# A change to a kernel

A Trainium2 kernel in raw Bass. Each change is traced through the code before it is run; then its result is given, and at the end why.

## The inputs

From the reference program:

~~~python
kernel_name = 'mk_vit_tower_postln_d1_tok_img1024_r4_ba3360'
~~~

The reference program's inputs, by name, type and shape:

~~~text
x: float32 [32, 3, 96, 96]
L0_tok_W: float32 [256, 768]
L0_tok_b: float32 [256]
L0_attn_bv_q: float32 [16, 16]
L0_attn_bv_k: float32 [16, 16]
L0_attn_bv_v: float32 [16, 16]
L0_ffn_gate_w: float32 [8, 256]
L0_ffn_gate_b: float32 [8]
L0_ffn_w1: float32 [8, 256, 352]
L0_ffn_b1: float32 [8, 352]
L0_ffn_w3: float32 [8, 256, 352]
L0_ffn_b3: float32 [8, 352]
L0_ffn_w2: float32 [8, 352, 256]
L0_ffn_b2: float32 [8, 256]
L0_ffn_sw1: float32 [256, 352]
L0_ffn_sb1: float32 [352]
L0_ffn_sw3: float32 [256, 352]
L0_ffn_sb3: float32 [352]
L0_ffn_sw2: float32 [352, 256]
L0_ffn_sb2: float32 [256]
~~~

## The kernel

This version passes the check below. Parts that the changes do not touch are left out, as marked.

~~~python
from contextlib import ExitStack
import concourse.bass as bass
from concourse import mybir
F32 = mybir.dt.float32
BF16 = mybir.dt.bfloat16
F32R = mybir.dt.float32r
I32 = mybir.dt.int32
ALU = mybir.AluOpType
ACT = mybir.ActivationFunctionType
AX = mybir.AxisListType
P = 128
EPS = 1e-5
MASKED = -1e30
def vit_layer(nc, patches_T, tok_wT, tok_b, bq, bk, bv_row, gate_wT, gate_b,
              w1, b1, w3, b3, w2, b2, sw1, sw3, sb13_T, sw2, sb2, out):
    K_IN, TOK = patches_T.shape
    D = tok_wT.shape[1]
    IMG = 36
    KC = K_IN // P
    C = D // P
# ... lines 21 to 33 stand in the diff
    HALVES = [(0, KC // 2), (KC // 2, KC)]
    NT = TOK // P
    TOP = 2
    DT = 3
    R = (TOP * TOK - E) // P + E
# ... lines 39 to 44 left out
    h1_dram = nc.dram_tensor("h1_rows", (TOK, D), F32).ap()
    y_dram = nc.dram_tensor("y_rows", (TOP * TOK + R * P, D), F32).ap()
    with ExitStack() as ctx:
        def sb(name, shape, dt=F32):
            return ctx.enter_context(nc.sbuf_tensor(name, shape, dt))
        def sem(name):
            return ctx.enter_context(nc.semaphore(name))
        with ExitStack() as early:
            def split(name, width):
                return early.enter_context(nc.sbuf_tensor(name, [P, KC, width], F32R))
            w_hi, w_lo = split("w_hi", D), split("w_lo", D)
            patch_hi = [split(f"patch_hi{i}", CH) for i in range(2)]
# ... lines 57 to 63 stand in the diff
        rank = sb("rank", [P, NT, E])
        hot = sb("hot", [P, TOP, NT, E])
# ... lines 66 to 68 left out
        work = sb("work", [P, 6 * HID])
        hidT = sb("hidT", [P, 2, NHC, P])
# ... lines 71 to 79 stand in the diff
        part = sb("part", [P, 1], I32)
        part_f = sb("part_f", [P, 1])
        head_i = sb("head_i", [P, 1], I32)
        head_f = sb("head_f", [P, 1])
        own_head = sb("own_head", [P, HPC])
# ... lines 85 to 89 left out
        eps = sb("eps", [P, 1])
        neg_one = sb("neg_one", [P, 1])
# ... lines 92 to 110 stand in the diff
        xg = gath[:, 0:2 * D].rearrange("p (u d) -> p u d", u=2)
        hsT = gath[:, TOP * NT * D:TOP * NT * D + 2 * NHC * GT].rearrange("p (u m t) -> p u m t", u=2, m=NHC)
        yg = gath[:, 0:TOP * NT * D].rearrange("p (t k d) -> p t k d", t=NT, k=TOP)
        QN = C * HPC * TT
        AN = NH * TT
        VN = NH * 32
        BN = max(2 * (QN + AN + VN), E * H2 + NE * D)
# ... lines 118 to 126 stand in the diff
        mv = sb("mv", [P, 2, 2])
        var_eps = sb("var_eps", [P, 2, 1])
# ... lines 129 to 179 left out
        ps_lo = ctx.enter_context(nc.psum_tensor("ps_lo", [P, 4, 512], F32))
        ps_hi = ctx.enter_context(nc.psum_tensor("ps_hi", [P, 4, 512], F32))
        slice_loaded = [sem(f"slice_loaded{i}") for i in range(len(SLICES))]
        small_loaded = sem("small_loaded")
        patch_loaded = [sem(f"patch_loaded{n}") for n in range(len(CHUNKS))]
# ... lines 185 to 194 left out
        lo_ready = sem("lo_ready")
        pool_lo_ready = sem("pool_lo_ready")
# ... lines 197 to 204 stand in the diff
        av_done = sem("av_done")
        zT_ready = sem("zT_ready")
# ... lines 207 to 212 left out
        h1_stored = sem("h1_stored")
# ... lines 214 to 263 left out
            return t if t < SF else t + R
        LOOP0 = 4
# ... lines 266 to 271 stand in the diff
        def y_bank(t):
            return ps_hi[:, 0 if t % 2 == 1 and t != SF - 1 else 3, 0:D]
        def routed_y_bank(r):
            return ps_hi[:, 0 if isinstance(r, int) and r == R - 1 else 3, 0:D]
        def sum_of(t):
            if t < DT:
                return acc[:, t, :]
            banks = [ps_hi[:, 2]] + [ps_lo[:, i] for i in (2, 3, 0, 1)] + [ps_hi[:, 1]]
            return banks[t - DT][:, 0:D]
        def small_inputs():
            return [(bias_d[:, :], tok_b), (qk[:, 0, :], bq), (qk[:, 1, :], bk),
                    (vrow[:, :], bv_row.partition_broadcast(P)),
# ... lines 284 to 287 left out
        def _(sp):
            s, m = CHUNKS[0]
            for i, (a, b) in enumerate(SLICES):
                sp.dma_start(wT[:, a:b, :],
                             tok_wT[a * P:b * P, :].rearrange("(k p) d -> p k d", p=P)).then_inc(slice_loaded[i], 16)
                sp.dma_start(patch[:, a:b, s:s + m], patches_T[a * P:b * P, s:s + m].rearrange(
                    "(k p) t -> p k t", p=P)).then_inc(slice_loaded[i], 16)
            for n, (s, m) in list(enumerate(CHUNKS))[1:]:
                sp.dma_start(patch[:, :, s:s + m],
                             patches_T[:, s:s + m].rearrange("(k p) t -> p k t", p=P)).then_inc(patch_loaded[n], 16)
                if n == 1:
                    for dst, src in small_inputs():
                        sp.dma_start(dst, src).then_inc(small_loaded, 16)
            full_rows = (HID // P) * P
            sp.dma_start(sb13[:, :, :], sb13_T).then_inc(sbias_loaded, 16)
            for e, (a, c, d) in [(SH, (sw1, sw3, sw2))] + [(e, (w1[e], w3[e], w2[e])) for e in range(E)]:
                for i, w in enumerate((a, c)):
                    sp.dma_start(w13[:, :, e * H2 + i * HID:e * H2 + (i + 1) * HID],
                                 w.rearrange("(c p) n -> p c n", p=P)).then_inc(weights_loaded, 16)
                sp.dma_start(w2s[:, 0:HID // P, e * D:(e + 1) * D],
                             d[0:full_rows, :].rearrange("(c p) n -> p c n", p=P)).then_inc(weights_loaded, 16)
                sp.dma_start(w2s[0:HID - full_rows, NHC - 1, e * D:(e + 1) * D],
                             d[full_rows:HID, :]).then_inc(weights_loaded, 16)
            with sp.Fori(0, NA - 1) as t:
# ... lines 312 to 318 stand in the diff
            sp.wait_ge(h1tr_done, NA)
            sp.dma_start(resid[:, 0:NT, :], h1_dram.rearrange("(t p) d -> p t d", p=P)).then_inc(resid_loaded, 16)
            for i, b in enumerate((b1, b3)):
                sp.dma_start(b13[:, 0:E * H2].rearrange("p (e x) -> p e x", e=E)[:, :, i * HID:(i + 1) * HID],
                             b.partition_broadcast(P)).then_inc(rbias_loaded, 16)
            sp.dma_start(b2b[:, 0:E * D].rearrange("p (e x) -> p e x", e=E),
                         b2.partition_broadcast(P)).then_inc(rbias_loaded, 16)
            sp.wait_ge(y_stored[0], 16 * ((R + 1) // 2))
            sp.wait_ge(y_stored[1], 16 * (R // 2))
            for t in range(NT):
                sp.dma_start(yg[:, t, :, :], y_dram[TOP * t * P:TOP * (t + 1) * P, :].rearrange(
                    "(p k) d -> p k d", k=TOP)).then_inc(yg_loaded[t], 16)
            for i, (a, b) in enumerate(BATCHES):
                sp.wait_ge(final_ready[i], b - a)
                sp.dma_start(out[a * P:b * P, :].rearrange("(t p) d -> p t d", p=P),
                             acc[:, a:b, :]).then_inc(out_stored, 16)
            sp.wait_ge(out_stored, 16 * len(BATCHES))
        @block.gpsimd
        def _(pool):
            chain = [0]
            def link(ins):
                chain[0] += 1
                ins.then_inc(pool_chain, 1)
                pool.wait_ge(pool_chain, chain[0])
            nc.gpsimd.memset(half_neg[:, :], -0.5)
            nc.gpsimd.memset(eps[:, :], EPS)
# ... lines 345 to 351 stand in the diff
            nc.gpsimd.affine_select(out=before[:, :], in_=ones_f[:, :], compare_op=ALU.is_gt, fill=0.0, base=0,
                                    pattern=[[1, P]], channel_multiplier=-1)
# ... lines 354 to 365 stand in the diff
            nc.gpsimd.tensor_copy(iota_b[:, :], iota_row[:, :])
            link(nc.gpsimd.tensor_copy(part_f[:, :], part[:, :]))
            nc.gpsimd.memset(sel[:, NT, :], 0.0).then_inc(consts_ready, 1)
            def inverse_deviation(t, u, rows):
                pool.wait_ge(mv_ready, t + 1)
                nc.gpsimd.tensor_tensor(var_eps[0:rows, u, :], mv[0:rows, u, 1:2], eps[0:rows, :],
                                        ALU.add).then_inc(vareps_ready, 1)
                pool.wait_ge(vareps_ready, t + 1)
                nc.gpsimd.tensor_tensor(rstd[0:rows, u, :], var_eps[0:rows, u, :], half_neg[0:rows, :],
                                        ALU.pow).then_inc(rstd_ready, 1)
# ... lines 376 to 383 stand in the diff
                pool.wait_ge(hi_ready, split_count(n, 1))
# ... lines 385 to 394 stand in the diff
                r = resid[:, g * GRP:(g + 1) * GRP, :]
                nc.gpsimd.tensor_tensor(r, r, b2b[:, SH * D:(SH + 1) * D].unsqueeze(1).broadcast_to([P, GRP, D]),
                                        ALU.add).then_inc(resid_ready, 1)
            def gather(r):
# ... lines 399 to 401 left out
                nc.gpsimd.indirect_dma_start(
                    out=xg[:, r % 2, :], out_offset=None, in_=h1_dram,
                    in_offset=bass.IndirectOffsetOnAxis(ap=idx[:, r:r + 1], axis=0),
                ).then_inc(xg_loaded[r % 2], 16)
            def scatter(r):
                pool.wait_ge(y_ready, SF + r + 1)
                nc.gpsimd.indirect_dma_start(
                    out=y_dram, out_offset=bass.IndirectOffsetOnAxis(ap=dest[:, r:r + 1], axis=0),
# ... lines 410 to 413 left out
            nc.gpsimd.tensor_tensor(ids[:, :, 0:R], in_tile,
                                    part_f[:, :].unsqueeze(1).broadcast_to([P, TOP * NT, R]), ALU.mult)
            for k in range(TOP):
                nc.gpsimd.tensor_tensor(ids[:, k * NT:(k + 1) * NT, R:2 * R], in_tile[:, k * NT:(k + 1) * NT, :],
                                        iota_f[:, 0:NT].unsqueeze(2).broadcast_to([P, NT, R]), ALU.mult)
            nc.gpsimd.tensor_copy(ids[:, NT:2 * NT, 2 * R:3 * R], in_tile[:, NT:2 * NT, :]).then_inc(ids_ready, 1)
            pool.wait_ge(h1_stored, 16 * NA)
# ... lines 421 to 429 left out
            for i, (a, b) in enumerate(BATCHES):
                pool.wait_ge(mv2_ready, b)
                nc.gpsimd.tensor_tensor(var_eps2[:, a:b], mv2[:, a:b, 1], eps[:, :].broadcast_to([P, b - a]),
                                        ALU.add).then_inc(vareps2_ready, 1)
                pool.wait_ge(vareps2_ready, i + 1)
                nc.gpsimd.tensor_tensor(rstd2[:, a:b], var_eps2[:, a:b], half_neg[:, :].broadcast_to([P, b - a]),
                                        ALU.pow).then_inc(rstd2_ready, 1)
                pool.wait_ge(rstd2_ready, i + 1)
                nc.gpsimd.tensor_tensor(nmr2[:, a:b], mv2[:, a:b, 0], rstd2[:, a:b],
                                        ALU.mult).then_inc(nmr2_ready, 1)
                pool.wait_ge(nmr2_ready, 2 * i + 1)
                nc.gpsimd.tensor_tensor(nmr2[:, a:b], nmr2[:, a:b], neg_one[:, :].broadcast_to([P, b - a]),
                                        ALU.mult).then_inc(nmr2_ready, 1)
        @block.scalar
        def _(act):
            def keep_hT(n):
# ... lines 446 to 462 stand in the diff
                nc.scalar.activation(h1T[:, :, bass.ds(t * TT, rows)],
                                     ps_hi[:, 3, 0:C * rows].rearrange("p (c t) -> p c t", c=C),
                                     ACT.Copy).then_inc(h1T_ready, 1)
# ... lines 466 to 470 left out
            for n, (s, m) in list(enumerate(CHUNKS))[1:]:
                act.wait_ge(patch_loaded[n], 16)
                for i, (a, b) in enumerate(HALVES):
                    if n >= 2:
                        act.wait_ge(*((half_done, n - 1) if i == 0 else (embed_done, C * (n - 1))))
                    nc.scalar.activation(patch_hi[n % 2][:, a:b, 0:m], patch[:, a:b, s:s + m],
# ... lines 477 to 495 stand in the diff
                rows, u, m = HC[i % NHC][1], bank_pair(i), i % NHC
                act.wait_ge(sup_done, i + 1)
# ... lines 498 to 502 left out
                nc.scalar.activation(sup1[0:rows, u, :], ps_lo[0:rows, 2 * u, 0:GT], ACT.Identity,
# ... lines 504 to 510 left out
                                     ACT.Silu).then_inc(shid_ready, 1)
            act.wait_ge(sbias_loaded, 16)
# ... lines 513 to 519 stand in the diff
            shared_silu(1)
            for i in range(2, UF):
                shared_up1(i)
                shared_silu(i)
            def keep_xT(r, u):
                act.wait_ge(xtr_done, r + 1)
                if not isinstance(r, int) or r >= 2:
                    act.wait_ge(mm1_done, r - 1)
                nc.scalar.activation(xT[:, u, :], ps_hi[:, 0, 0:C * P], ACT.Copy).then_inc(xT_ready, 1)
            def silu(r, u):
                act.wait_ge(gated_ready, r + 1)
                if not isinstance(r, int) or r >= 2:
                    act.wait_ge(htr_done, r - 1)
                nc.scalar.activation(hid[:, u, :], gated[:, u, :], ACT.Silu).then_inc(hid_ready, 1)
            def keep_hidT(r, u):
                act.wait_ge(htr_done, r + 1)
                if not isinstance(r, int) or r >= 2:
                    act.wait_ge(mm2_done, SF + r - 1)
                nc.scalar.activation(hidT[:, u, 0:NHC - 1, :], ps_hi[:, 1, 0:(NHC - 1) * P], ACT.Copy)
                rows = HC[-1][1]
                nc.scalar.activation(hidT[0:rows, u, NHC - 1, :], ps_hi[0:rows, 1, (NHC - 1) * P:NHC * P],
                                     ACT.Copy).then_inc(hidT_ready, 1)
            def step(r, u):
                if not isinstance(r, int) or r + 1 < R:
                    keep_xT(r + 1, 1 - u)
                if not isinstance(r, int) or r >= 1:
# ... lines 546 to 574 left out
        def _(dve):
            chain = [0]
            def link(ins):
                chain[0] += 1
                ins.then_inc(dve_chain, 1)
                dve.wait_ge(dve_chain, chain[0])
# ... lines 581 to 584 left out
            def rest_of_chunk(n):
                s, m = CHUNKS[n]
# ... lines 587 to 600 left out
            v.tensor_scalar(own_head[:, :], iota_f[:, 0:HPC], head_f[:, :], None, ALU.is_equal)
            v.tensor_scalar(full[:, :], iota_f[:, 0:NT], float(P), None, ALU.mult)
# ... lines 603 to 606 left out
            v.tensor_scalar(vs[:, 0, :], vrow[:, :], 0.0, None, ALU.is_gt)
            link(v.tensor_scalar(vs[:, 1, :], vrow[:, :], 0.0, None, ALU.is_lt))
            link(v.tensor_tensor(sgn[:, 4:6, :], sgn[:, 0:2, :], sgn[:, 2:4, :], ALU.subtract))
            link(v.tensor_tensor(sgn_v[:, :], vs[:, 0, :], vs[:, 1, :], ALU.subtract))
# ... lines 611 to 625 stand in the diff
                dve.wait_ge(tr_done, t + 1)
                if not isinstance(t, int) or t >= 2:
                    dve.wait_ge(av_done, t - 1)
                heads = vt[u][0:rows, :].rearrange("p (h x) -> p h x", x=64)
                for j in range(2):
                    last = v.tensor_tensor(heads[:, :, 48 * j:48 * j + HD],
                                           ps_hi[0:rows, 2, 0:D].rearrange("p (h j x) -> p h j x", j=2, x=HD)[:, :, j, :],
                                           sgn_v[0:rows, :].rearrange("p (h j x) -> p h j x", j=2, x=HD)[:, :, j, :],
                                           ALU.mult)
                last.then_inc(v_ready, 1)
            def residual(t, u, rows):
# ... lines 637 to 645 stand in the diff
                dve.wait_ge(consts_ready, 1)
                dve.wait_ge(stats_ready, t + 1)
                v.bn_aggr(mv[0:rows, u, :], stats[0:rows, u, :]).then_inc(mv_ready, 1)
            def normalise(t, u, rows):
                dve.wait_ge(rstd_ready, t + 1)
# ... lines 651 to 682 stand in the diff
                link(v.tensor_reduce(lmax[:, :], lgp, AX.X, ALU.max))
                v.tensor_tensor(lg[:, :, :], lgp, lmax[:, :].unsqueeze(2).broadcast_to([P, NT, E]),
                                ALU.subtract).then_inc(shifted_ready, 1)
                dve.wait_ge(exp_done, 1)
                link(v.tensor_reduce(lsum[:, :], lex[:, :, :], AX.X, ALU.add))
                link(v.reciprocal(lrec[:, :], lsum[:, :]))
                link(v.tensor_tensor(probs[:, :, :], lex[:, :, :], lrec[:, :].unsqueeze(2).broadcast_to([P, NT, E]),
                                     ALU.mult))
                link(v.tensor_tensor(biased[:, :, :], probs[:, :, :], gb[:, :].unsqueeze(1).broadcast_to([P, NT, E]),
                                     ALU.add))
            def compare():
                other = biased[:, :, :].unsqueeze(2).broadcast_to([P, NT, E, E])
                own = biased[:, :, :].unsqueeze(3).broadcast_to([P, NT, E, E])
                v.tensor_tensor(pair_a[:, :, :, :], other, own, ALU.is_gt)
                link(v.tensor_tensor(pair_b[:, :, :, :], other, own, ALU.is_equal))
            def select():
                link(v.tensor_tensor(pair_b[:, :, :, :], pair_b[:, :, :, :],
                                     tri_i[:, :, :].unsqueeze(1).broadcast_to([P, NT, E, E]), ALU.mult))
                link(v.tensor_tensor(pair_a[:, :, :, :], pair_a[:, :, :, :], pair_b[:, :, :, :], ALU.add))
                link(v.tensor_reduce(rank[:, :, :], pair_a[:, :, :, :], AX.X, ALU.add))
# ... lines 703 to 706 left out
                link(v.tensor_tensor(tmp[:, :, :, :], hot[:, :, :, :],
                                     probs[:, :, :].unsqueeze(1).broadcast_to([P, TOP, NT, E]), ALU.mult))
                v.tensor_reduce(rw[:, :, :], tmp[:, :, :, :], AX.X, ALU.add).then_inc(rw_ready, 1)
            def gate(r, u):
                e = dve.value_load(eid[0:1, bass.ds(r, 1)], min_val=0, max_val=E - 1)
                dve.wait_ge(mm1_done, r + 1)
                if not isinstance(r, int) or r >= 1:
                    dve.wait_ge(gated_ready, r)
                for i, (dst, done) in enumerate(((up1, up1_ready), (up3, up3_ready))):
                    v.tensor_tensor(dst, ps_lo[:, u * 2 + i, 0:HID], b13[:, bass.ds(e * H2 + i * HID, HID)],
                                    ALU.add).then_inc(done, 1)
# ... lines 718 to 723 left out
                v.tensor_tensor(gated[:, u, :], up1, up3, ALU.mult).then_inc(gated_ready, 1)
            def keep_y(r, u):
                dve.wait_ge(mm2_done, SF + r + 1)
                e = dve.value_load(eid[0:1, bass.ds(r, 1)], min_val=0, max_val=E - 1)
                if not isinstance(r, int) or r >= 2:
                    dve.wait_ge(y_stored[u], r // 2 * 16 if isinstance(r, int) else (r - u) * 8)
                v.tensor_tensor(yb[:, u, :], routed_y_bank(r), b2b[:, bass.ds(e * D, D)],
                                ALU.add).then_inc(y_ready, 1)
            def shared_gate(i):
# ... lines 733 to 739 left out
                v.scalar_tensor_tensor(out=sgated[0:rows, u, :], in0=ps_lo[0:rows, 2 * u + 1, 0:GT],
                                       scalar=sb13[0:rows, 1, m:m + 1], in1=sup1[0:rows, u, :],
                                       op0=ALU.add, op1=ALU.mult).then_inc(sgated_ready, 1)
            def keep_shared(t):
                dve.wait_ge(mm2_done, shared_place(t) + 1)
                dve.wait_ge(resid_ready, t // GRP + 1)
                v.tensor_tensor(acc[:, t, :], y_bank(t), resid[:, t, :], ALU.add).then_inc(y_ready, 1)
# ... lines 747 to 750 left out
            def find_slots():
# ... lines 752 to 765 left out
                link(v.tensor_reduce(slot_f[:, :, :], tmp[:, :, :, :], AX.X, ALU.add))
# ... lines 767 to 771 left out
                v.tensor_tensor(in_tile, iota_b[:, 0:R].unsqueeze(1).broadcast_to([P, TOP * NT, R]),
                                hi_b[:, :].unsqueeze(2).broadcast_to([P, TOP * NT, R]),
                                ALU.is_equal).then_inc(in_tile_ready, 1)
            def find_experts():
                link(v.tensor_tensor(tend[:, :], tstart[:, :], ntile[:, :], ALU.add))
                link(v.tensor_tensor(cmp_e[:, :, :], iota_f[:, 0:R].unsqueeze(2).broadcast_to([P, R, E]),
                                     tend[:, :].unsqueeze(1).broadcast_to([P, R, E]), ALU.is_ge))
                link(v.tensor_reduce(eid_f[:, :], cmp_e[:, :, :], AX.X, ALU.add))
                link(v.tensor_scalar(eid_c[:, :], eid_f[:, :], float(E - 1), None, ALU.min))
                v.tensor_copy(eid[:, :], eid_c[:, :]).then_inc(eid_ready, 1)
            def positions(k):
                last = v.tensor_tensor(at_pos[:, k * NT:(k + 1) * NT, :],
                                       iota_b[:, :].unsqueeze(1).broadcast_to([P, NT, P]),
                                       lo_b[:, k * NT:(k + 1) * NT].unsqueeze(2).broadcast_to([P, NT, P]),
# ... lines 786 to 788 left out
            def find_tokens():
                dve.wait_ge(index_done, 1)
                link(v.tensor_copy(idx_f[:, :], ps_hi[:, 2, 0:4 * R]))
                link(v.scalar_tensor_tensor(out=idx_f[:, 0:R], in0=idx_f[:, R:2 * R], scalar=float(P),
                                            in1=idx_f[:, 0:R], op0=ALU.mult, op1=ALU.add))
                dve.wait_ge(spare_ready, 1)
                v.tensor_copy(idx[:, :], idx_f[:, 0:R]).then_inc(idx_ready, 1)
            def find_rows():
                link(v.scalar_tensor_tensor(out=dest_f[:, :], in0=idx_f[:, 0:R], scalar=float(TOP),
                                            in1=idx_f[:, 2 * R:3 * R], op0=ALU.mult, op1=ALU.add))
                link(v.tensor_tensor(dest_f[:, :], dest_f[:, :], spare[:, :], ALU.subtract))
                link(v.tensor_tensor(dest_f[:, :], dest_f[:, :], idx_f[:, 3 * R:4 * R], ALU.mult))
                link(v.tensor_tensor(dest_f[:, :], dest_f[:, :], spare[:, :], ALU.add))
# ... lines 802 to 808 stand in the diff
            shared_gate(2)
            select()
# ... lines 811 to 832 left out
            with dve.Fori(LOOP0, LOOP1 - 1, 2) as r:
# ... lines 834 to 843 left out
            def combine(t):
                dve.wait_ge(yg_loaded[t], 16)
                dve.wait_ge(y_ready, shared_place(t) + 1)
                for k, done in enumerate((mix0_ready, mix_ready)):
                    v.scalar_tensor_tensor(out=acc[:, t, :], in0=yg[:, t, k, :], scalar=rw[:, k, t:t + 1],
                                           in1=acc[:, t, :], op0=ALU.mult, op1=ALU.add).then_inc(done, 1)
# ... lines 850 to 856 left out
            def finish(i):
                dve.wait_ge(rstd2_ready, i + 1)
                for t in range(NT - 2, NT):
                    v.tensor_scalar(acc[:, t, :], sum_of(t), mv2[:, t, 0:1], rstd2[:, t:t + 1],
                                    ALU.subtract, ALU.mult).then_inc(final_ready[i], 1)
# ... lines 862 to 870 left out
        def _(pe):
            mm = nc.tensor.matmul
            def embed(n):
                s, m = CHUNKS[n]
                if n >= 2:
                    pe.wait_ge(hT_ready, C * (n - 1))
                for i, (a, b) in enumerate(SLICES if n == 0 else HALVES):
# ... lines 878 to 882 left out
                    for c in range(C):
                        for k in range(a, b):
                            ws = [w[:, k, c * P:(c + 1) * P] for w in (w_hi, w_lo)]
                            ps = [x[n % 2][:, k, 0:m] for x in (patch_hi, patch_lo)]
                            for j, (x, y) in enumerate(((1, 0), (0, 0), (0, 1))):
                                last = mm(ps_hi[:, (n % 2) * C + c, 0:m], ws[x], ps[y],
                                          start=(k == 0 and j == 0), stop=(k == KC - 1 and j == 2))
                        if b == KC:
                            last.then_inc(embed_done, 1)
# ... lines 892 to 929 stand in the diff
                pe.wait_ge(zT_ready, t + 1)
                if t >= 1:
                    pe.wait_ge(h1_ready, t)
                for c in range(C):
                    last = nc.tensor.transpose(ps_hi[0:rows, 1, c * P:(c + 1) * P],
                                               zT[:, u, c * rows:(c + 1) * rows], ident[:, :])
                last.then_inc(ztr_done, 1)
            def h1_transpose(t, rows):
                pe.wait_ge(h1_ready, t + 1)
                if not isinstance(t, int) or t >= 1:
                    pe.wait_ge(h1T_ready, t)
                for c in range(C):
                    last = nc.tensor.transpose(ps_hi[:, 3, c * rows:(c + 1) * rows],
                                               htok[0:rows, bass.ds(t, 1), c * P:(c + 1) * P], ident[0:rows, 0:rows])
                last.then_inc(h1tr_done, 1)
            def logits(t):
                pe.wait_ge(h1T_ready, t + 1)
                lo, hi = t * TT // P, (TOK if t == NA - 1 else (t + 1) * TT) // P
                for k in range(lo, hi):
                    for c in range(C):
                        last = mm(ps_hi[:, 2, D + k * E:D + (k + 1) * E], h1T[:, c, k * P:(k + 1) * P], gwT[:, c, :],
# ... lines 951 to 953 left out
            def x_transpose(r, u):
                if isinstance(r, int) and r == 0:
                    pe.wait_ge(y_ready, SF - 2)
                pe.wait_ge(xg_loaded[u], 16 * (r // 2 + 1) if isinstance(r, int) else (r - u + 2) * 8)
                if not isinstance(r, int) or r >= 1:
                    pe.wait_ge(xT_ready, r)
                for c in range(C):
                    last = nc.tensor.transpose(ps_hi[:, 0, c * P:(c + 1) * P],
                                               xg[:, u, c * P:(c + 1) * P], ident[:, :])
                last.then_inc(xtr_done, 1)
            def up(r, u):
                e = pe.value_load(eid[0:1, bass.ds(r, 1)], min_val=0, max_val=E - 1)
# ... lines 966 to 970 left out
                for i in range(2):
                    for c in range(C):
                        last = mm(ps_lo[:, u * 2 + i, 0:HID], xT[:, u, c * P:(c + 1) * P],
                                  w13[:, c, bass.ds(e * H2 + i * HID, HID)], start=(c == 0), stop=(c == C - 1))
                last.then_inc(mm1_done, 1)
            def hid_transpose(r, u):
                pe.wait_ge(hid_ready, r + 1)
                if not isinstance(r, int) or r >= 1:
                    pe.wait_ge(hidT_ready, r)
                for j, (s, m) in enumerate(HC):
                    last = nc.tensor.transpose(ps_hi[0:m, 1, j * P:(j + 1) * P], hid[:, u, s:s + m], ident[:, :])
                last.then_inc(htr_done, 1)
            def down(r, u):
                e = pe.value_load(eid[0:1, bass.ds(r, 1)], min_val=0, max_val=E - 1)
                pe.wait_ge(hidT_ready, r + 1)
                if isinstance(r, int) and r == R - 1:
# ... lines 987 to 989 left out
                for j, (s, m) in enumerate(HC):
                    last = mm(routed_y_bank(r), hidT[0:m, u, j, :], w2s[0:m, j, bass.ds(e * D, D)],
                              start=(j == 0), stop=(j == NHC - 1))
                last.then_inc(mm2_done, 1)
            def step(r, u):
                up(r, u)
                if not isinstance(r, int) or r + 1 < R:
                    x_transpose(r + 1, 1 - u)
                if not isinstance(r, int) or r >= 1:
                    hid_transpose(r - 1, 1 - u)
                if not isinstance(r, int) or r >= 2:
                    down(r - 2, u)
            def shared_up(i, halves=(0, 1)):
# ... lines 1003 to 1009 stand in the diff
                    pe.wait_ge(gated_ready, R - 1 + i - UF)
                for j in halves:
                    at = SH * H2 + j * HID + s
                    for c in range(C):
                        last = mm(ps_lo[0:rows, 2 * u + j, 0:GT], w13[:, c, at:at + rows],
# ... lines 1015 to 1017 left out
            def shared_down(t):
# ... lines 1019 to 1022 left out
                elif t == 1:
                    pe.wait_ge(zT_ready, NA)
# ... lines 1025 to 1032 left out
                for j, (s, m) in enumerate(HC):
                    last = mm(y_bank(t), hsT[0:m, g % 2, j, x:x + P], w2s[0:m, j, SH * D:(SH + 1) * D],
                              start=(j == 0), stop=(j == NHC - 1))
                last.then_inc(mm2_done, 1)
            def prefix():
                pe.wait_ge(sel_ready, 1)
                mm(ps_hi[:, 2, 0:(NT + 1) * E], before[:, :], sel[:, :, :], start=True, stop=False)
                for t in range(NT):
                    last = mm(ps_hi[:, 2, (t + 1) * E:(NT + 1) * E].rearrange("p (t e) -> p t e", e=E), ones_bf[:, :],
                              sel[:, t, :].unsqueeze(1).broadcast_to([P, NT - t, E]), start=False, stop=(t == NT - 1))
                last.then_inc(prefix_done, 1)
            def slot_tokens():
                pe.wait_ge(at_pos_ready, 1)
                pe.wait_ge(ids_ready, 1)
                for i in range(TOP * NT):
                    last = mm(ps_hi[:, 2, 0:4 * R], at_pos[:, i, :], ids[:, i, :], start=(i == 0),
                              stop=(i == TOP * NT - 1))
# ... lines 1050 to 1056 stand in the diff
            scores(1, TT)
            pe.wait_ge(hT_ready, C * len(CHUNKS))
            to_tokens(0, TT)
            for t in range(NA):
# ... lines 1061 to 1070 left out
                if t >= 1:
                    z_transpose(t - 1, (t - 1) % 2, TT)
                attend(t, t % 2, rows[t])
# ... lines 1074 to 1086 stand in the diff
            shared_up(3)
            shared_down(0)
# ... lines 1089 to 1108 left out
            with pe.Fori(LOOP0, LOOP1 - 1, 2) as r:
# ... lines 1110 to 1113 left out
            def begin_sum(t):
                pe.wait_ge(y_ready, shared_place(t) + 1)
                mm(sum_of(t), ident[:, :], acc[:, t, :], start=True, stop=False)
            def end_sum(t):
                pe.wait_ge(yg_loaded[t], 16)
                for k in range(TOP):
                    last = mm(sum_of(t), diag[:, t - DT, k, :], yg[:, t, k, :], start=False, stop=(k == TOP - 1))
# ... lines 1121 to 1140 left out
def kernel(**inputs):
# ... lines 1142 to 1145 left out
    B, C, H, W = a["x"].shape
    PS = 16
    h, w = H // PS, W // PS
    D = a["tok_W"].shape[0]
# ... lines 1150 to 1171 left out
~~~

## The check

Each version is built for the chip and then run in the instruction-level simulator with its race detector on. The run must end, and the outputs must be finite and agree with the reference within bounds. A version can fail by a data race, a semaphore race, a deadlock, NaN or inf, wrong values, a read of memory that it has not written, or a refusal by the build. The simulator fills memory that was never written with NaN and refuses most reads of bytes that still belong to an earlier tile.

## Change 1, to the kernel above

~~~diff
--- before.py
+++ after.py
@@ -21,13 +21,13 @@
     NH, HD = 16, 16
     HPC = P // HD
     GROUPS = P // 32
-    BH = 4
     E, _, HID = w1.shape
     SH = E
     NE = E + 1
-    TT = 3 * IMG
-    NA = -(-TOK // TT)
-    LAST = TOK - (NA - 1) * TT
+    TI = 2
+    TT = TI * IMG
+    PL = P // TI
+    NA = TOK // TT
     CH = 8 * IMG
     CHUNKS = [(s, min(CH, TOK - s)) for s in range(0, TOK, CH)]
     SLICES = [(0, 1), (1, KC // 2), (KC // 2, KC)]
@@ -57,7 +57,6 @@
             patch_lo = [split(f"patch_lo{i}", CH) for i in range(2)]
         htok = sb("htok", [P, NA, D])
         h1T = sb("h1T", [P, C, TOK])
-        zT = sb("zT", [P, 2, C * TT])
         lex = sb("lex", [P, NT, E])
         probs = sb("probs", [P, NT, E])
         biased = sb("biased", [P, NT, E])
@@ -71,9 +70,8 @@
         yb = sb("yb", [P, 2, D])
         ident = sb("ident", [P, P])
         ident_bf = sb("ident_bf", [P, P], BF16)
-        zeros_tt = sb("zeros_tt", [TT, TT])
-        mask_f = sb("mask_f", [TT, TT])
-        mask_bf = sb("mask_bf", [TT, TT], BF16)
+        zeros = sb("zeros", [P, IMG])
+        mask_bf = sb("mask_bf", [P, IMG], BF16)
         before = sb("before", [P, P], BF16)
         ones_bf = sb("ones_bf", [P, P], BF16)
         ones_f = sb("ones_f", [P, P])
@@ -92,19 +90,17 @@
         wT = sb("wT", [P, KC, D])
         bias_d = sb("bias_d", [P, C])
         qk = sb("qk", [P, 2, C])
-        vrow = sb("vrow", [P, D])
         sgn = sb("sgn", [P, 6, C])
         sgn_qk = sb("sgn_qk", [P, C])
         sel_qk = sb("sel_qk", [P, C, HPC])
-        vs = sb("vs", [P, 2, D])
-        sgn_v = sb("sgn_v", [P, D])
         gwT = sb("gwT", [P, C, E])
         gb = sb("gb", [P, E])
         w13 = sb("w13", [P, C, NE * H2])
         w2s = sb("w2s", [P, NHC, NE * D])
-        hT_acc = sb("hT_acc", [P, C * TOK])
+        hT_acc = sb("hT_acc", [P, C * TOK // IMG * PL])
         hT = hT_acc[:, :].rearrange("p (c t) -> p c t", c=C)
-        acc = hT_acc[:, :].rearrange("p (t d) -> p t d", t=NT)
+        hT_images = hT_acc[:, :].rearrange("p (c i s) -> p c i s", c=C, s=PL)
+        acc = hT_acc[:, 0:NT * D].rearrange("p (t d) -> p t d", t=NT)
         resid = htok
         gath = sb("gath", [P, KC * TOK])
         patch = gath[:, :].rearrange("p (k t) -> p k t", k=KC)
@@ -118,9 +114,13 @@
         scratch = sb("scratch", [P, BN])
         sb13 = sb("sb13", [P, 2, NHC])
         qx = [scratch[:, i * QN:(i + 1) * QN].rearrange("p (c h t) -> p c h t", c=C, h=HPC) for i in range(2)]
-        att = [scratch[:, 2 * QN + i * AN:2 * QN + (i + 1) * AN].rearrange("p (b x) -> p b x", b=NH // BH)
-               for i in range(2)]
+        att = [scratch[:, 2 * QN + i * AN:2 * QN + (i + 1) * AN].rearrange("p (h t) -> p h t", h=NH) for i in range(2)]
         vt = [scratch[:, 2 * (QN + AN) + i * VN:2 * (QN + AN) + (i + 1) * VN] for i in range(2)]
+        spare_at = 2 * (QN + AN + VN)
+        vrow = scratch[:, spare_at:spare_at + D]
+        vs = scratch[:, spare_at + D:spare_at + 3 * D].rearrange("p (i d) -> p i d", i=2)
+        sgn_v = scratch[:, spare_at + 3 * D:spare_at + 4 * D]
+        zT = scratch[:, spare_at + 4 * D:spare_at + 4 * D + 2 * C * TT].rearrange("p (u x) -> p u x", u=2)
         b13 = scratch[:, 0:E * H2]
         b2b = scratch[:, E * H2:E * H2 + NE * D]
         stats = sb("stats", [P, 2, 6])
@@ -197,8 +197,12 @@
         half_done = sem("half_done")
         hT_ready = sem("hT_ready")
         q_ready = sem("q_ready")
+        sel_ready_qk = sem("sel_ready_qk")
         scores_done = sem("scores_done")
         sig_done = sem("sig_done")
+        q1_ready = sem("q1_ready")
+        hT_cleared = sem("hT_cleared")
+        att_cleared = sem("att_cleared")
         tr_done = sem("tr_done")
         vt_cleared = sem("vt_cleared")
         v_ready = sem("v_ready")
@@ -266,6 +270,11 @@
         LOOP1 = R - 1
         def split_count(n, i):
             return 2 * (i + 1) if n == 0 else 2 * len(SLICES) + 2 * (n - 1) + i + 1
+        def query_operands(t, u, c):
+            shape = [P, HPC, TI, IMG]
+            return (qx[u][:, c, :, :].rearrange("p h (i q) -> p h i q", i=TI),
+                    hT_images[:, c, bass.ds(t * TI, TI), 0:IMG].unsqueeze(1).broadcast_to(shape),
+                    sel_qk[:, c, :].unsqueeze(2).unsqueeze(3).broadcast_to(shape))
         POOL_FROM = 2
         def bank_pair(i):
             return (i + 1) % 2 if i < UF else (i - UF + 1) % 2
@@ -312,7 +321,7 @@
                 sp.wait_ge(h1_ready, t + 1)
                 sp.dma_start(h1_dram[bass.ds(t * TT, TT), :], htok[0:TT, bass.ds(t, 1), :]).then_inc(h1_stored, 16)
             sp.wait_ge(h1_ready, NA)
-            sp.dma_start(h1_dram[(NA - 1) * TT:TOK, :], htok[0:LAST, NA - 1, :]).then_inc(h1_stored, 16)
+            sp.dma_start(h1_dram[(NA - 1) * TT:TOK, :], htok[0:TT, NA - 1, :]).then_inc(h1_stored, 16)
             sp.wait_ge(av_done, NA)
             sp.dma_start(b2b[:, SH * D:(SH + 1) * D], sb2.partition_broadcast(P)).then_inc(sb2_loaded, 16)
             sp.wait_ge(h1_stored, 16 * NA)
@@ -345,7 +354,7 @@
             nc.gpsimd.memset(neg_one[:, :], -1.0)
             nc.gpsimd.iota(part[:, :], [[0, 1]], base=0, channel_multiplier=1)
             nc.gpsimd.iota(iota_row[:, :], [[1, P]], base=0, channel_multiplier=0)
-            nc.gpsimd.memset(zeros_tt[:, :], 0.0)
+            nc.gpsimd.memset(zeros[:, :], 0.0)
             link(nc.gpsimd.memset(ones_f[:, :], 1.0))
             nc.gpsimd.affine_select(out=ident[:, :], in_=ones_f[:, :], compare_op=ALU.is_equal, fill=0.0, base=0,
                                     pattern=[[-1, P]], channel_multiplier=1)
@@ -354,12 +363,8 @@
             nc.gpsimd.affine_select(out=tri_i[:, :, :], in_=ones_f[:, 0:E * E].rearrange("p (e j) -> p e j", e=E),
                                     compare_op=ALU.is_gt, fill=0.0, base=0,
                                     pattern=[[1, E], [-1, E]], channel_multiplier=0)
-            link(nc.gpsimd.affine_select(out=mask_f[:, :], in_=zeros_tt[:, :], compare_op=ALU.is_ge, fill=MASKED,
-                                         base=0, pattern=[[1, TT]], channel_multiplier=-1))
-            link(nc.gpsimd.affine_select(out=mask_bf[:, :].rearrange("p (a q) -> p a q", q=IMG),
-                                         in_=mask_f[:, :].rearrange("p (a q) -> p a q", q=IMG),
-                                         compare_op=ALU.is_ge, fill=MASKED, base=0,
-                                         pattern=[[-IMG, TT // IMG], [0, IMG]], channel_multiplier=1))
+            link(nc.gpsimd.affine_select(out=mask_bf[:, :], in_=zeros[:, :], compare_op=ALU.is_ge, fill=MASKED,
+                                         base=0, pattern=[[1, IMG]], channel_multiplier=-1))
             nc.gpsimd.tensor_copy(ident_bf[:, :], ident[:, :])
             nc.gpsimd.tensor_copy(ones_bf[:, :], ones_f[:, :])
             nc.gpsimd.tensor_copy(iota_f[:, :], iota_row[:, :])
@@ -376,8 +381,17 @@
             nc.gpsimd.iota(idx[:, :], [[P, R]], base=TOP * TOK, channel_multiplier=1).then_inc(pool_chain, 1)
             pool.wait_ge(pool_chain, chain[0] + 1)
             nc.gpsimd.tensor_copy(spare[:, :], idx[:, :]).then_inc(spare_ready, 1)
+            nc.gpsimd.memset(hT_images[:, :, :, IMG:PL], 0.0).then_inc(hT_cleared, 1)
             for i in range(2):
                 nc.gpsimd.memset(vt[i][:, :], 0.0).then_inc(vt_cleared, 1)
+                nc.gpsimd.memset(att[i][:, :, :], 0.0).then_inc(att_cleared, 1)
+            def second_queries(t, u):
+                pool.wait_ge(sel_ready_qk, 1)
+                pool.wait_ge(hT_ready, C if isinstance(t, int) and t < 2 else C * len(CHUNKS))
+                if not isinstance(t, int) or t >= 2:
+                    pool.wait_ge(scores_done, t * C - C)
+                nc.gpsimd.tensor_tensor(*query_operands(t, u, 1), ALU.mult).then_inc(q1_ready, 1)
+            second_queries(0, 0)
             a, b = HALVES[1]
             for n, (s, m) in list(enumerate(CHUNKS))[POOL_FROM:]:
                 pool.wait_ge(patch_loaded[n], 16)
@@ -385,10 +399,15 @@
                 pool.wait_ge(embed_done, C * (n - 1))
                 nc.gpsimd.tensor_tensor(patch_lo[n % 2][:, a:b, 0:m], patch[:, a:b, s:s + m],
                                         patch_hi[n % 2][:, a:b, 0:m], ALU.subtract).then_inc(pool_lo_ready, 1)
-            with pool.Fori(0, NA - 2, 2) as t:
-                inverse_deviation(t, 0, TT)
-                inverse_deviation(t + 1, 1, TT)
-            inverse_deviation(NA - 1, 0, LAST)
+                second_queries(n - 1, n - 1 & 1)
+            with pool.Fori(1, NA - 4, 2) as t:
+                second_queries(t + 2, 1)
+                inverse_deviation(t - 1, 0, TT)
+                second_queries(t + 3, 0)
+                inverse_deviation(t, 1, TT)
+            second_queries(NA - 1, 1)
+            for t in range(NA - 4, NA):
+                inverse_deviation(t, t % 2, TT)
             pool.wait_ge(sb2_loaded, 16)
             pool.wait_ge(resid_loaded, 16)
             for g in range(NT // GRP):
@@ -446,17 +465,19 @@
                 s, m = CHUNKS[n]
                 for c in range(C):
                     act.wait_ge(embed_done, C * n + c + 1)
-                    nc.scalar.activation(hT[:, c, s:s + m], ps_hi[:, (n % 2) * C + c, 0:m], ACT.Identity,
+                    nc.scalar.activation(hT_images[:, c, s // IMG:(s + m) // IMG, 0:IMG],
+                                         ps_hi[:, (n % 2) * C + c, 0:m].rearrange("p (i q) -> p i q", q=IMG),
+                                         ACT.Identity,
                                          bias=bias_d[:, c:c + 1]).then_inc(hT_ready, 1)
             def sigmoid(t, u, rows):
                 if not isinstance(t, int) or t >= 2:
                     act.wait_ge(av_done, t - 1)
-                banks = NH // BH // C
-                for c in range(C):
-                    act.wait_ge(scores_done, t * C + c + 1)
+                act.wait_ge(scores_done, t * C + C)
+                for i in range(TI):
+                    keys, queries = slice(i * PL, i * PL + IMG), slice(i * IMG, (i + 1) * IMG)
                     nc.scalar.activation(
-                        att[u][0:rows, c * banks:(c + 1) * banks, 0:BH * rows],
-                        ps_lo[0:rows, c * banks:(c + 1) * banks, 0:BH * rows],
+                        att[u][keys, :, queries].rearrange("p (c h) q -> p c h q", c=C),
+                        ps_lo[keys, C * u:C * (u + 1), 0:HPC * IMG].rearrange("p c (h q) -> p c h q", h=HPC),
                         ACT.Sigmoid).then_inc(sig_done, 1)
             def keep_h1T(t, rows):
                 act.wait_ge(h1tr_done, t + 1)
@@ -477,19 +498,19 @@
                                          ACT.Copy).then_inc(hi_ready, 1)
                 if n == 1:
                     act.wait_ge(small_loaded, 16 * len(small_inputs()))
+                    act.wait_ge(hT_cleared, 1)
                 keep_hT(n - 1)
+            act.wait_ge(att_cleared, 2)
             sigmoid(0, 0, TT)
             keep_hT(len(CHUNKS) - 1)
             sigmoid(1, 1, TT)
             sigmoid(2, 0, TT)
-            with act.Fori(2, NA - 4, 2) as t:
+            with act.Fori(2, NA - 3, 2) as t:
                 sigmoid(t + 1, 1, TT)
                 keep_h1T(t - 2, TT)
                 sigmoid(t + 2, 0, TT)
                 keep_h1T(t - 1, TT)
-            sigmoid(NA - 2, 1, TT)
-            keep_h1T(NA - 5, TT)
-            sigmoid(NA - 1, 0, LAST)
+            sigmoid(NA - 1, 1, TT)
             keep_h1T(NA - 4, TT)
             keep_h1T(NA - 3, TT)
             def shared_up1(i):
@@ -513,7 +534,7 @@
             shared_up1(0)
             keep_h1T(NA - 2, TT)
             shared_up1(1)
-            keep_h1T(NA - 1, LAST)
+            keep_h1T(NA - 1, TT)
             act.wait_ge(shifted_ready, 1)
             nc.scalar.activation(lex[:, :, :], lg[:, :, :], ACT.Exp).then_inc(exp_done, 1)
             shared_silu(0)
@@ -611,15 +632,12 @@
             link(v.tensor_tensor(sgn_qk[:, :], sgn[:, 4, :], sgn[:, 5, :], ALU.mult))
             for c in range(C):
                 last = v.tensor_scalar(sel_qk[:, c, :], own_head[:, :], sgn_qk[:, c:c + 1], None, ALU.mult)
-            link(last)
-            def queries(t, u, rows):
-                for c in range(C):
-                    if not isinstance(t, int) or t >= 2:
-                        dve.wait_ge(scores_done, t * C - (C - c) - 1)
-                    v.tensor_tensor(qx[u][:, c, :, 0:rows],
-                                    hT[:, bass.ds(c, 1), bass.ds(t * TT, rows)].broadcast_to([P, HPC, rows]),
-                                    sel_qk[:, c, :].unsqueeze(2).broadcast_to([P, HPC, rows]),
-                                    ALU.mult).then_inc(q_ready, 1)
+            last.then_inc(sel_ready_qk, 1)
+            dve.wait_ge(sel_ready_qk, 1)
+            def queries(t, u):
+                if not isinstance(t, int) or t >= 2:
+                    dve.wait_ge(scores_done, t * C - C - 1)
+                v.tensor_tensor(*query_operands(t, u, 0), ALU.mult).then_inc(q_ready, 1)
             def values(t, u, rows):
                 if isinstance(t, int) and t == 0:
                     dve.wait_ge(vt_cleared, 2)
@@ -637,9 +655,9 @@
                 dve.wait_ge(av_done, t + 1)
                 if not isinstance(t, int) or t >= 2:
                     dve.wait_ge(ztr_done, t - 1)
-                v.tensor_tensor(zT[:, u, 0:C * rows].rearrange("p (c t) -> p c t", c=C),
-                                ps_hi[:, 0, 0:C * rows].rearrange("p (c t) -> p c t", c=C),
-                                hT[:, :, bass.ds(t * TT, rows)], ALU.add).then_inc(zT_ready, 1)
+                v.tensor_tensor(zT[:, u, :].rearrange("p (c i q) -> p c i q", c=C, i=TI),
+                                ps_hi[:, 0, 0:C * TT].rearrange("p (c i q) -> p c i q", c=C, i=TI),
+                                hT_images[:, :, bass.ds(t * TI, TI), 0:IMG], ALU.add).then_inc(zT_ready, 1)
             def moments(t, u, rows):
                 dve.wait_ge(ztr_done, t + 1)
                 v.bn_stats(stats[0:rows, u, :], ps_hi[0:rows, 1, 0:D]).then_inc(stats_ready, 1)
@@ -651,32 +669,31 @@
                 v.tensor_scalar(htok[0:rows, bass.ds(t, 1), :], ps_hi[0:rows, 1, 0:D],
                                 mv[0:rows, u, 0:1], rstd[0:rows, u, :], ALU.subtract,
                                 ALU.mult).then_inc(h1_ready, 1)
-            def tile(t, u, rows, next_rows, after_rows=TT):
-                if after_rows:
-                    queries(t + 2, u, after_rows)
-                if next_rows:
-                    values(t + 1, 1 - u, next_rows)
+            def tile(t, u, ahead=2):
+                if ahead == 2:
+                    queries(t + 2, u)
+                if ahead:
+                    values(t + 1, 1 - u, P)
                 if not isinstance(t, int) or t >= 1:
                     moments(t - 1, 1 - u, TT)
-                residual(t, u, rows)
+                residual(t, u, TT)
                 if not isinstance(t, int) or t >= 1:
                     normalise(t - 1, 1 - u, TT)
             rest_of_chunk(2)
             dve.wait_ge(hT_ready, C)
-            queries(0, 0, TT)
+            queries(0, 0)
             rest_of_chunk(3)
-            queries(1, 1, TT)
+            queries(1, 1)
             dve.wait_ge(hT_ready, C * len(CHUNKS))
-            values(0, 0, TT)
-            tile(0, 0, TT, TT)
-            with dve.Fori(1, NA - 5, 2) as t:
-                tile(t, 1, TT, TT)
-                tile(t + 1, 0, TT, TT)
-            tile(NA - 4, 1, TT, TT)
-            tile(NA - 3, 0, TT, TT, LAST)
-            tile(NA - 2, 1, TT, LAST, 0)
-            tile(NA - 1, 0, LAST, 0, 0)
-            moments(NA - 1, 0, LAST)
+            values(0, 0, P)
+            tile(0, 0)
+            with dve.Fori(1, NA - 4, 2) as t:
+                tile(t, 1)
+                tile(t + 1, 0)
+            tile(NA - 3, 1)
+            tile(NA - 2, 0, 1)
+            tile(NA - 1, 1, 0)
+            moments(NA - 1, 1, TT)
             def softmax():
                 dve.wait_ge(logits_done, 1)
                 lgp = ps_hi[:, 2, D:D + NT * E].rearrange("p (t e) -> p t e", e=E)
@@ -802,7 +819,7 @@
                 v.tensor_copy(dest[:, :], dest_f[:, :]).then_inc(dest_ready, 1)
             dve.wait_ge(sbias_loaded, 16)
             shared_gate(0)
-            normalise(NA - 1, 0, LAST)
+            normalise(NA - 1, 1, TT)
             shared_gate(1)
             softmax()
             compare()
@@ -892,38 +909,38 @@
                         elif b == KC // 2 and c == C - 1:
                             last.then_inc(half_done, 1)
             def scores(t, rows):
-                for b in range(NH // BH):
-                    c, h = b * BH // HPC, b * BH % HPC
-                    if h == 0:
-                        pe.wait_ge(q_ready, C * t + c + 1)
-                        if t >= 1:
-                            pe.wait_ge(sig_done, C * (t - 1) + c + 1)
-                    bank = ps_lo[0:rows, b, 0:BH * rows].rearrange("p (h q) -> p h q", h=BH)
-                    mm(bank, ident_bf[0:rows, 0:rows],
-                       mask_bf[0:rows, 0:rows].unsqueeze(1).broadcast_to([rows, BH, rows]), start=True, stop=False)
-                    last = mm(bank, hT[:, c, t * TT:t * TT + rows], qx[t % 2][:, c, h:h + BH, 0:rows],
-                              start=False, stop=True)
-                    if h + BH == HPC:
-                        last.then_inc(scores_done, 1)
+                if t >= 2:
+                    pe.wait_ge(sig_done, TI * (t - 1))
+                for c in range(C):
+                    pe.wait_ge((q_ready, q1_ready)[c], t + 1)
+                    banks = [ps_lo[i * PL:i * PL + IMG, C * (t % 2) + c, 0:HPC * IMG].rearrange(
+                        "p (h q) -> p h q", h=HPC) for i in range(TI)]
+                    for i in range(TI):
+                        mm(banks[i], ident_bf[:, 0:IMG], mask_bf[:, :].unsqueeze(1).broadcast_to([P, HPC, IMG]),
+                           start=True, stop=False)
+                    for i in range(TI):
+                        at = (t * TI + i) * PL
+                        last = mm(banks[i], hT[:, c, at:at + IMG], qx[t % 2][:, c, :, i * IMG:(i + 1) * IMG],
+                                  start=False, stop=True)
+                    last.then_inc(scores_done, 1)
             def to_tokens(t, rows):
                 if t >= 1:
                     pe.wait_ge(v_ready, t)
                 for c in range(C):
-                    last = nc.tensor.transpose(ps_hi[0:rows, 2, c * P:(c + 1) * P], hT[:, c, bass.ds(t * TT, rows)],
+                    last = nc.tensor.transpose(ps_hi[:, 2, c * P:(c + 1) * P], hT[:, c, t * P:(t + 1) * P],
                                                ident[:, :])
                 last.then_inc(tr_done, 1)
             def attend(t, u, rows):
                 pe.wait_ge(v_ready, t + 1)
                 if t >= 1:
                     pe.wait_ge(zT_ready, t)
+                pe.wait_ge(sig_done, TI * (t + 1))
                 for c in range(C):
-                    pe.wait_ge(sig_done, C * t + c + 1)
                     for j in range(2):
                         for g in range(GROUPS):
                             h = (c * GROUPS + g) * 2 + j
-                            x = h % BH * rows
                             last = mm(ps_hi[32 * g:32 * g + 32, 0, c * rows:(c + 1) * rows],
-                                      vt[u][0:rows, h * 32:(h + 1) * 32], att[u][0:rows, h // BH, x:x + rows],
+                                      vt[u][:, h * 32:(h + 1) * 32], att[u][:, h, :],
                                       start=(j == 0), stop=(j == 1))
                 last.then_inc(av_done, 1)
             def z_transpose(t, u, rows):
@@ -1003,7 +1020,7 @@
                 g, m, u = i // NHC, i % NHC, bank_pair(i)
                 s, rows = HC[m]
                 if i < 2:
-                    pe.wait_ge(sig_done, C * NA)
+                    pe.wait_ge(sig_done, TI * NA)
                 elif i < UF:
                     pe.wait_ge(sgated_ready, i - 1)
                 else:
@@ -1050,7 +1067,7 @@
                 last.then_inc(index_done, 1)
             for n in range(len(CHUNKS) - 1):
                 embed(n)
-            rows = [TT] * (NA - 1) + [LAST]
+            rows = [TT] * NA
             pe.wait_ge(consts_ready, 1)
             scores(0, TT)
             embed(len(CHUNKS) - 1)
@@ -1074,13 +1091,13 @@
                 if t >= 2:
                     h1_transpose(t - 2, TT)
             shared_up(0, [1])
-            z_transpose(NA - 1, (NA - 1) % 2, LAST)
+            z_transpose(NA - 1, (NA - 1) % 2, TT)
             pe.wait_ge(v_ready, NA)
             logits(NA - 4)
             h1_transpose(NA - 2, TT)
             logits(NA - 3)
             shared_up(1)
-            h1_transpose(NA - 1, LAST)
+            h1_transpose(NA - 1, TT)
             logits(NA - 2)
             logits(NA - 1)
             shared_up(2)
~~~

### Trace

1. Hunks in diff order.
 - Constants: TT goes from 3*36 to TI*IMG=72, PL=64, NA=TOK//TT; BH and LAST are gone.
 - SBUF: zT leaves its own tensor. Masks shrink to [P,36]. vrow, vs, sgn_v and zT move into scratch at spare_at. hT_acc is padded to 64 columns per image, and acc takes its first NT*D.
 - Semaphores: sel_ready_qk, q1_ready, hT_cleared and att_cleared are new.
 - `query_operands` is new. SP's last h1 store takes `TT` rows in place of `LAST`.
 - Pool: one mask select, pad and att memsets, `second_queries`, a new loop.
 - ACT: padded keep_hT, sigmoid per image, new loop bounds.
 - DVE: queries only for c=0, residual on the padded view, new tile loop.
 - PE: scores per image in ps_lo banks 2*(t%2)+c, to_tokens in 128 columns, attend over 128 rows, sig_done counts.

2. Sizes. NH*HD gives D=256 and C=2. CH=288, and four chunks are consistent with rest_of_chunk(3) being the last. TOK=1152 (32 images, NT=9) fits DT=3 plus six banks in `sum_of`. Then NA=16 exactly. hT_acc is 2*1152//36*64=4096 floats; hT is [P,2,2048], hT_images [P,2,32,64], acc 2304 ≤ 4096. to_tokens(15) ends at column 2048. The views fit.

3. Does the scratch tail fit inside BN? QN=1152, AN=1152, VN=512, so spare_at=5632. The tail ends at 5632+1024+288=6944. BN is max(5632, E*H2+NE*D). KC*TOK=6912 for KC=6 fits hsT exactly if NHC=3 and GT=384 (4608+2304). With E=8 and HID=341, which suit that, the second term is 5456+2304=7760, above 6944. This closes for those shapes.

4. Is b2b or b13 written over live tail bytes? The SH slice of b2b, loaded after `sp.wait_ge(av_done, NA)`, starts at 5456+2048=7504, past zT's end at 6944. The rest waits for `h1tr_done, NA`, which follows every h1_ready, hence every ztr_done, so zT and sgn_v have no reader left. Closed.

5. Space change for these shapes: htok +5120, hT_acc +7168, masks −864, vrow/vs/sgn_v −4096, zT −1728, scratch 7936→7760 floats −704. Net is +4896 bytes per partition. Too many declarations are left out to form the total, so a refusal for space stays possible. Tensors overlaying the early region: htok grows by 5120 and zT leaves, so later names such as ident move up by 3392 bytes, away from it. htok's first write follows ztr_done for tile 0, issued by PE after the last embed. No new overlap there.

6. Mask: select keeps 0 where q−p≥0, else −1e30, over all 128 partitions. `ident_bf[:, 0:IMG]` with K=128 picks rows 0..35, giving the causal mask of one image. Values are finite, so zero weights add nothing bad. Cross-image pairs are no longer masked but never computed: see step 8.

7. Does the second `start=True` in a bank wipe the first? Outputs are partitions 0..35 (quadrants 0,1) and 64..99 (quadrants 2,3). The Trainium skill's PSUM page says the zero region is the bank times the quadrants written, so they are independent. Starts 0 and 64 are legal column positions. 8*36=288 columns fit a bank.

8. What does attend read in att outside the two blocks? Pool memsets both att buffers; ACT waits `att_cleared, 2` before sigmoid(0), then writes only keys 0..35×queries 0..35 and keys 64..99×queries 36..71. PE waits `sig_done, TI*(t+1)`, which follows the memset transitively. Pad rows and cross blocks stay 0. vt rows 36..63 come from hT pad columns, cleared by Pool and ordered by `act.wait_ge(hT_cleared, 1)` before the first keep_hT; PE reads after hT_ready. Thus 0*0, no NaN.

9. Score banks: t=0 uses 0,1; t=1 uses 2,3; t=2 waits sig_done≥2, meaning both sigmoid(0) parts; t=15 waits 28, through tile 13. Sigmoid reads `C*u:C*(u+1)` with u=t%2, matching, after scores_done 2t+2. att reuse waits av_done t−1. shared_up(0) uses banks 2,3 and waits 32, after sigmoid(15). No collision.

10. qx reuse: DVE for c=0 waits scores_done 2t−3, the first increment of tile t−2; Pool for c=1 waits 2t−2, the second. t=2 gives 1 and 2; t=15 gives 27 and 28. The halves are disjoint and each has its own semaphore, single incrementer. sel_qk: `last.then_inc(sel_ready_qk, 1)` covers the earlier op, as VectorE's queue is strict FIFO, and both readers wait. Operands have three free dimensions, the same depth as `compare()`; all SBUF, so GpSimd may take them.

11. hT reads: queries(0), queries(1) and second_queries(0), (1) touch images 0..3, all in chunk 0, behind hT_ready≥2. Later ones wait 8. `n - 1 & 1` parses as (n−1)&1: 1 for n=2, 0 for n=3.

12. Loops. DVE: tile 0; Fori(1,12,2) gives 1..12; then 13, 14, 15. queries reach 15 in tile 13, values reach 15 in tile 14. ACT: sigmoid 0,1,2; t=2..12 gives 3..14 and keep_h1T 0..11; then 15, 12, 13, with 14 and 15 later. Pool: t=1..11 gives second 3..14 and inverse 0..11; then second 15, inverse 12..15. Parities agree. SP stores 0..14, then rows 1080..1152.

13. Can Pool's order deadlock the start? second_queries(0) needs embed(0) and keep_hT(0), neither of which needs Pool's chunk-2 split. embed(2) follows that split; scores(0) has q1. second_queries(2) waits hT_ready 8, needing embed(3), whose Pool split is issued just before; ACT's keep_hT(3) needs scores(0), which does not need it. Closed.

14. Steady state: second(t+2) sits behind inverse(t−2), which needs moments(t−2) in DVE tile t−1 and z_transpose(t−2) in PE pass t−1. If PE pass t issues scores(t+2), no cycle arises. That loop body is partly left out; scores(1) before the loop supports t+2.

15. residual: [P,2,2,36] on all three operands. PSUM columns are 144. logits(0) is an empty range, as 108//128 also was before; logits(15) covers k=8. Group 0 of shared_up needs h1T tiles 0..5, long finished by pass 15. acc's overwrite of hT comes in DVE after its last residual and behind mm2_done; Pool's last hT read precedes scores(15). Closed.

16. Weighing: every printed access closes. The riskiest new one is PE reading zero blocks of att, closed by `act.wait_ge(att_cleared, 2)` and the sig_done wait. What remains is the unformable SBUF total and step 14's PE loop body, which is partly left out. The forecast is a pass, with a build refusal as the next likeliest result.

Verdict before the run: it passes the check (chance of passing: 79 in 100).

### Result

The version passed the check.

## Why change 1 passed

A near version failed with a data race:

~~~text
PsumBankConflict: PSUM bank conflict (core 0): Activation READ(ps_lo) and the earlier PE WRITE(ps_lo) both use PSUM bank 2, partitions 0-31, and nothing orders them: the earlier instruction is PE instruction #583 and engine Activation is only synchronized with PE instructions through #580.
Prior Instruction I-2372 :  PE Matmult out=[dt.float32@ps_lo_set+1024:[[2048, 36], [1, 288]]] in=[dt.float32@scratch_set+1152:[[7936, 128], [72, 8], [1, 36]], dt.float32@hT_acc_set+1920:[[4096, 128], [1, 36]]] start_tensor_calc=False stop_tensor_calc=True tile_size=(128, 64) tile_position=(0, 0) 
[cut]
~~~

From that version to this one:

~~~diff
--- before.py
+++ after.py
@@ -511,7 +511,5 @@
                 sigmoid(t + 2, 0, TT)
                 keep_h1T(t - 1, TT)
-            sigmoid(NA - 2, 1, TT)
-            keep_h1T(NA - 5, TT)
-            sigmoid(NA - 1, 0, TT)
+            sigmoid(NA - 1, 1, TT)
             keep_h1T(NA - 4, TT)
             keep_h1T(NA - 3, TT)
~~~

The easiest place to break is the ACT tail after `act.Fori(2, NA - 3, 2)`. With NA=16 the loop takes t=2, 4, ..., 12 and runs sigmoids 3 to 14, so exactly tile 15 remains. `sigmoid(NA - 1, 1, TT)` handles it: it waits scores_done 32 and reads `C * u:C * (u + 1)` = banks 2 and 3, where scores(15) writes. In the other direction, scores(15) waits sig_done 28, which covers sigmoid 13, the last earlier reader of those banks.

The near version still ran `sigmoid(NA - 2, 1, TT)` there, a second pass over tile 14 with the wrong parity. Its own waits are av_done 13 and scores_done 30, neither of which covers scores(15), yet it reads banks 2 and 3, which scores(15) writes. The message names an Activation read of bank 2 against a PE write. That write's operands fit scores(15), c=0, i=0: `hT_acc_set+1920` is 15*2*64 and `scratch_set+1152` is qx[1]. That matmul is the third of scores(15), after two mask matmuls, so #581 to #583 fit its first three and #580 is the PE instruction just before it. ACT was synchronized through #580 and so with none of scores(15). The deciding rule is the message's: two engines in one bank and quadrant must be ordered. The Trainium skill's PSUM page states the same hazard. The pass settles only the simulator; a chip run is not run.

The trace in hindsight. The forecast was right. Steps 9 and 12 decided it: bank parity with the waits, and the recount of the ACT loop ending in sigmoid 15.

Step 3's "5456+2304=7760" does not hold: the near version's message prints a scratch row of 7936, above 5632, so E*H2+NE*D is 7936 (HID=352 if E=8). The HID=341 was a guess. Step 4's "starts at 5456+2048=7504" should be 7936-256=7680, still past 6944. Step 5's "7936→7760 floats −704" should be no change, making the net +5600 bytes, not +4896.

The pass settles the open space doubt; the 7936 row likely settles the scratch tail. Step 14 rested on a PE loop partly left out, and the message speaks against its "scores(1) before the loop supports t+2". In the near version keep_h1T(11), with its wait for h1tr_done 12, came before the extra sigmoid, and PE pass 13 ends with h1_transpose(11). Had pass 13 issued scores(15) earlier, that wait would have ordered #583, so scores(15) likely comes in pass 14. The step's conclusion of no cycle stands with the pass.

To carry over. When a change alters the tile count or its parity and buffers are chosen by t%2, list which tiles each engine's loop covers, then check that every peeled call after it names the next tile with that tile's own bank parity.
